# A change to a kernel

A Trainium2 kernel in raw Bass. Each change is traced through the code before it is run; then its result is given, and at the end why.

## The inputs

From the reference program:

~~~python
kernel_name = 'mk_conv_seq_d2_conv_nchw256_r2_d65dff'
~~~

The reference program's inputs, by name, type and shape:

~~~text
x: float32 [16, 128, 32, 32]
L0_conv_gn_scale: float32 [128]
L0_conv_gn_bias: float32 [128]
L0_conv_Wq: float32 [128, 128]
L0_conv_bq: float32 [128]
L0_conv_Wk: float32 [128, 128]
L0_conv_bk: float32 [128]
L0_conv_Wv: float32 [128, 128]
L0_conv_bv: float32 [128]
L0_conv_Wp: float32 [128, 128]
L0_conv_bp: float32 [128]
L1_conv_gn_w: float32 [128]
L1_conv_gn_b: float32 [128]
L1_conv_qkv_w: float32 [384, 128]
L1_conv_qkv_b: float32 [384]
L1_conv_proj_w: float32 [128, 128]
L1_conv_proj_b: float32 [128]
~~~

## The kernel

This version passes the check below. Parts that the changes do not touch are left out, as marked.

~~~python
from contextlib import ExitStack
import math
import concourse.bass as bass
from concourse import mybir
F32 = mybir.dt.float32
F32R = mybir.dt.float32r
ALU = mybir.AluOpType
ACT = mybir.ActivationFunctionType
AX = mybir.AxisListType
C = 128
N = 1024
HALF = 512
KT = N // C
HEADS = 4
DH = C // HEADS
SPLIT = 3 * DH
STEPS = 2 * KT
NVEC = 12
RING = 4
SCALE = 1.0 / math.sqrt(C)
EPS = (1e-6, 1e-5)
WQ, WK, WV, WP = range(4)
GAMMA, BETA, BQ, BK, BV, BP = range(6)
GAPS = 4 * STEPS
MAXES = 2 * KT * HEADS
FIRST = MAXES // 2
def folded(pieces):
    out = []
    for name, arg, offset, *at in pieces:
        for back in range(4):
            here = [g - GAPS * back if g is not None and g // GAPS == back else None for g in at]
            if any(g is not None for g in here):
                out.append((name, arg, offset - back, *here))
    return out
TILE_GAPS, TILE_FIRST = 8, 41
def tile_pieces(t, first):
    return [("score1", (t, 0), 0, first, None, None),
            ("score1", (t, 1), 0, first + 1, None, None),
            ("max1", t, 0, None, None, first + 1),
            ("exp1", t, 0, None, first + 1, None),
            ("rinv", t, 0, None, None, first + 3),
            ("turn", t, 0, first + 3, first + 3, None),
            ("pv1a", t, 0, first + 5, first + 6, None),
            ("pv1b", t, 0, first + 6, None, None)]
BLOCK1 = [(p[0], p[1], -1) + p[3:] for t in range(KT) for p in tile_pieces(t, TILE_FIRST + TILE_GAPS * t)] + [
    ("out", 0, -1, GAPS + 13, None, GAPS + 13), ("out", 1, -1, GAPS + 42, None, GAPS + 43),
]
VALUES = [("pv", n, 0, 8 * n + 11, None, None) for n in range(STEPS // 2)]
MAX_EARLY = (
    19, 25, 27, 27, 28, 35, 36, 36, 38, 43, 44, 47, 51, 53, 53, 57, 59, 60, 64, 65, 66, 67, 67, 68, 69, 71, 76, 77,
    78, 81, 82, 83, 86, 87,
)
MAX_LATE = (
    19, 24, 25, 28, 29, 30, 31, 31, 33, 34, 41, 44, 45, 47, 48, 50, 51, 54, 55, 59, 60, 62, 62, 67, 68, 69, 73, 73,
    74, 79,
)
MAX_AT = sorted([(g, 0) for g in MAX_EARLY] + [(g, 1) for g in MAX_LATE])
EARLY_MAX = [("max", n, 1, g, None, g) for n, (g, late) in enumerate(MAX_AT) if not late]
LATE_MAX = [("max", n, 1, g, None, g) for n, (g, late) in enumerate(MAX_AT) if late]
SHIFTS = [
    ("gather", 0, 1, None, None, 55), ("shift", 0, 1, 58, None, 58), ("gather", 1, 1, None, None, GAPS + 24),
    ("shift", 1, 1, GAPS + 28, None, GAPS + 28),
]
NEXT0 = [
    ("stats0", 0, 2, None, None, 40), ("mean0", 0, 2, 46, None, 46), ("var0", 0, 2, 49, None, 49),
    ("affine0", 0, 2, None, None, 61), ("norm0", 0, 2, None, GAPS + 1, None),
    ("q0", 0, 2, GAPS + 5, GAPS + 5, GAPS + 5), ("q0", 1, 2, GAPS + 5, GAPS + 5, GAPS + 5),
    ("k0", 0, 2, GAPS + 6, GAPS + 6, GAPS + 8), ("k0", 1, 2, GAPS + 7, GAPS + 7, GAPS + 8),
    ("v0", 0, 2, GAPS + 11, GAPS + 11, None), ("v0", 1, 2, GAPS + 20, GAPS + 20, None),
]
CHAIN = [
    ("save", 0, 0, None, 34, None), ("sums", 0, 0, 45, 45, None), ("recip", (0, 0), 0, None, None, 49),
    ("recip", (0, 1), 0, None, None, 52), ("recip", (0, 2), 0, None, None, 54), ("recip", (0, 3), 0, None, None, 57),
    ("proj", 0, 0, 61, None, 61), ("stats1", 0, 0, None, None, 62), ("save", 1, 0, None, GAPS + 2, None),
    ("sums", 1, 0, GAPS + 7, GAPS + 7, None), ("recip", (1, 0), 0, None, None, GAPS + 10),
    ("recip", (1, 1), 0, None, None, GAPS + 11), ("recip", (1, 2), 0, None, None, GAPS + 15),
    ("recip", (1, 3), 0, None, None, GAPS + 15), ("proj", 1, 0, GAPS + 19, None, GAPS + 19),
    ("stats1", 1, 0, None, None, GAPS + 20), ("mean1", 0, 0, GAPS + 22, None, GAPS + 22),
    ("var1", 0, 0, GAPS + 23, None, GAPS + 24), ("affine1", 0, 0, None, None, GAPS + 27),
    ("norm1", 0, 0, None, GAPS + 31, None), ("q1", 0, 0, GAPS + 36, GAPS + 36, GAPS + 37),
    ("q1", 1, 0, GAPS + 36, GAPS + 36, GAPS + 37), ("k1", 0, 0, GAPS + 38, GAPS + 38, GAPS + 39),
    ("k1", 1, 0, GAPS + 38, GAPS + 38, GAPS + 39), ("v1", 0, 0, GAPS + 40, GAPS + 40, None),
    ("v1", 1, 0, GAPS + 41, GAPS + 41, None),
]
ROUND = folded(EARLY_MAX + BLOCK1 + VALUES + CHAIN + NEXT0 + SHIFTS + LATE_MAX)
ADD_THEN = {
    2: (("scale", 1, -1),), 4: (("form", 0, 0),), 6: (("rstd", 1, -1),), 20: (("rstd", 0, 2), ("scale", 0, 0),),
}
HEAD = [
    ("norm0", 0, 0, None, 0, None), ("stats0", 0, 1, None, None, 0),
    ("q0", 0, 0, 1, 1, 1), ("k0", 0, 0, 2, 2, 2), ("mean0", 0, 1, 3, None, 3), ("k0", 1, 0, 4, 4, 4),
    ("q0", 1, 0, 5, 5, 5), ("var0", 0, 1, 6, None, 6),
] + [("max", n, 0, 10 + n, None, 10 + n) for n in range(FIRST)] + [
    ("v0", 0, 0, 18, 18, None), ("v0", 1, 0, 19, 19, None), ("affine0", 0, 1, None, None, 20),
    ("gather", 0, 0, None, None, 10 + FIRST), ("shift", 0, 0, 11 + FIRST, None, 11 + FIRST)]
HEAD_GAPS = 12 + FIRST
FIRST_MAX = [*range(4), *(g for g in range(10, 24) for _ in range(2))]
ROUND_FIRST = [p for p in ROUND if (p[0] not in ("max", "gather", "shift") or p[2]) and p[:3] != ("pv", 0, 0)] + [
    ("pv", 0, 0, 8, None, None)] + [
    ("max", FIRST + n, 0, g, None, g) for n, g in enumerate(FIRST_MAX)] + [
    ("gather", 1, 0, None, None, 24), ("shift", 1, 0, 25, None, 25)]
END_AT = {(KT - 5 + n, -2): g for n, g in enumerate((1, 9, 18, 27, 36))}
END_AT.update({(0, -1): 46, (1, -1): 55})
def end_tile_pieces(t, offset, first):
    return [("score1", (t, 0), offset, first, None, None), ("score1", (t, 1), offset, first + 1, None, None),
            ("max1", t, offset, None, None, first + 1), ("exp1", t, offset, None, first + 1, None),
            ("rinv", t, offset, None, None, first + 3), ("turn", t, offset, first + 4, first + 4, None),
            ("pv1a", t, offset, first + 7, first + 8, None), ("pv1b", t, offset, first + 8, None, None)]
TILE_PIECES = ("score1", "max1", "exp1", "rinv", "turn", "pv1a", "pv1b")
END_PIECES = [("out", 1, -2, 45, None, 45), ("pv", 0, 0, 8, None, None)] + [
    (name, arg, -1, g, g, g) for name, arg, g in (("q1", 0, 38), ("q1", 1, 38), ("k1", 0, 40), ("k1", 1, 40))] + [
    ("v1", 0, -1, 45, 45, None), ("v1", 1, -1, 45, 45, None)]
ROUND_END = [p for p in ROUND if p[0] not in TILE_PIECES and p[:3] not in [q[:3] for q in END_PIECES]] + [
    p for (t, offset), first in END_AT.items() for p in end_tile_pieces(t, offset, first)] + END_PIECES
DIRECT = 2
LAST_TILE, LAST_FIRST, LAST_SPACE = 2, 3, 4
def last_tile_pieces(t, offset, first):
    return [("score1", (t, 0), offset, first, None, None), ("score1", (t, 1), offset, first, None, None),
            ("max1", t, offset, None, None, first), ("exp1", t, offset, None, first + 1, None),
            ("rinv", t, offset, None, None, first + 2), ("turn", t, offset, first + 5, first + 5, None),
            ("pv1a", t, offset, first + 10, first + 10, None), ("pv1b", t, offset, first + 10, None, None)]
def tile_of(piece):
    return piece[1][0] if piece[0] == "score1" else piece[1]
LAST_TILES = [(t, -2) for t in range(LAST_TILE, KT)] + [(t, -1) for t in range(KT)]
LAST_AT = {tile: LAST_FIRST + LAST_SPACE * n for n, tile in enumerate(LAST_TILES)}
LAST_BLOCK1 = [p for tile in LAST_TILES for p in last_tile_pieces(*tile, LAST_AT[tile])]
LAST_CHAIN = [
    ("save", 1, -1, None, 4, None), ("sums", 1, -1, 4, 4, None), ("recip", (1, 0), -1, None, None, 5),
    ("recip", (1, 1), -1, None, None, 5), ("recip", (1, 2), -1, None, None, 8), ("recip", (1, 3), -1, None, None, 8),
    ("proj", 1, -1, 14, None, 14), ("stats1", 1, -1, None, None, 14),
    ("mean1", 0, -1, 16, None, 15), ("var1", 0, -1, 17, None, 16), ("affine1", 0, -1, None, None, 17),
    ("norm1", 0, -1, None, 18, None),
    ("q1", 0, -1, 22, 22, 22), ("q1", 1, -1, 22, 22, 22), ("k1", 0, -1, 24, 24, 24), ("k1", 1, -1, 24, 24, 24),
    ("v1", 0, -1, 34, 34, None), ("v1", 1, -1, 34, 34, None),
]
ROUND_LAST = [p for p in folded(VALUES) if p[2] == -1] + LAST_CHAIN + LAST_BLOCK1 + [
    ("out", 0, -2, LAST_AT[3, -2] + 11, None, LAST_AT[3, -2] + 11),
    ("out", 1, -2, LAST_AT[KT - 1, -2] + 11, None, LAST_AT[KT - 1, -2] + 11),
    ("out", 0, -1, LAST_AT[3, -1] + 11, None, LAST_AT[3, -1] + 11),
    ("out", 1, -1, LAST_AT[KT - 1, -1] + 11, None, LAST_AT[KT - 1, -1] + 11),
]
LAST_GAPS = LAST_AT[KT - 1, -1] + 12
PE, SC, VE = 3, 4, 5
BANKED = {"max": VE, "q0": VE, "k0": VE, "q1": VE, "k1": VE, "v0": SC, "v1": SC, "mean0": VE, "var0": VE, "mean1": VE,
          "var1": VE, "shift": VE, "sums": SC, "proj": VE, "out": VE}
IN_ACC = ("q0", "k0", "q1", "k1")
def rounds_of(images):
    return [("head", 0, HEAD_GAPS)] + [("round", i, GAPS if i < images else LAST_GAPS) for i in range(images + 1)]
def pieces_of(kind, i, engine, gap, images):
    table = (HEAD if kind == "head" else ROUND_FIRST if i == 0 else ROUND_END if i == images - 1
             else ROUND_LAST if i == images else ROUND)
    return [(p[0], p[1], i + p[2]) for p in table if p[engine] == gap and 0 <= i + p[2] < images]
def all_pieces(engine, images):
    out, before = [], 0
    for kind, i, gaps in rounds_of(images):
        out += [(piece, before + gap) for gap in range(gaps) for piece in pieces_of(kind, i, engine, gap, images)]
        before += gaps
    return out
def in_head(piece):
    return head_maximum(piece) or (piece[2] == 0 and piece[0] in ("q0", "k0", "v0"))
def head_maximum(piece):
    return piece[0] == "max" and piece[2] == 0 and piece[1] < FIRST
BANKS = 5
FIRST_PIECES = [(("mean0", 0, 0), -1), (("var0", 0, 0), -1)]
def bank_uses(images):
    back = {VE: dict(all_pieces(VE, images)), SC: dict(all_pieces(SC, images))}
    uses, counts, last, free = {}, [[0, 0] for _ in range(BANKS)], [None] * BANKS, [(-1, 0)] * BANKS
    for piece, _ in FIRST_PIECES + all_pieces(PE, images):
        if piece[0] in BANKED:
            shared = (0, 1, 3, 4) if in_head(piece) else (0, 1)
            in_acc = piece[0] in IN_ACC and piece[1] == 0 and piece != ("k0", 0, 0)
            b = 2 if in_acc else min(shared, key=lambda n: free[n])
            uses[piece] = (b, sum(counts[b]), counts[b][0], counts[b][1], last[b])
            last[b] = BANKED[piece[0]]
            free[b] = (back[last[b]].get(piece, -1), len(uses))
            counts[b][0 if last[b] == VE else 1] += 1
    return uses
def bass_two_attention_blocks(nc, x, weights, vectors, constants, out):
    images = x.shape[0]
    x_dram = x.rearrange("b c h w -> b c (h w)")
    out_dram = out.rearrange("b c h w -> b c (h w)")
    uses = bank_uses(images)
    TWO_SETS = KT * (images - 2) + LAST_TILE
    def bank_of(piece):
        return uses[piece][0]
    def filled(piece):
        return uses[piece][1] + 1
    def given_back(piece):
        return uses[piece][2 if BANKED[piece[0]] == VE else 3] + 1
    def tile_set(j, t):
        return (t - LAST_TILE) % 2 if KT * j + t >= TWO_SETS else 0
    def tiles_before(j, t):
        T = KT * j + t
        return T if T <= TWO_SETS else T - 1
    def block_of(i, half, kt):
        return i * 2 * (KT - 1) + half * (KT - 1) + kt - 1
    def ring_slot(i, half, kt):
        return block_of(i, half, kt) % RING
    with ExitStack() as ctx:
        def sb(name, shape, dt=F32):
            return ctx.enter_context(nc.sbuf_tensor(name, shape, dt))
        def ps(name, shape, dt=F32):
            return ctx.enter_context(nc.psum_tensor(name, shape, dt))
        def sem(name):
            return ctx.enter_context(nc.semaphore(name))
        wts = sb("wts", [C, 8, C])
        vecs = sb("vecs", [C, NVEC])
        consts = sb("consts", [C, 3, C])
        wq_scaled = sb("wq_scaled", [C, 2, C])
        bq_scaled = sb("bq_scaled", [C, 2])
        wp_scaled = sb("wp_scaled", [C, C])
        wv_turned = sb("wv_turned", [C, C])
        wv_proj = sb("wv_proj", [C, C])
        proj_bias = sb("proj_bias", [C, 2])
        ones = sb("ones", [C, DH])
        minus_half = sb("minus_half", [C, 1])
        xin = sb("xin", [C, N])
        x1 = sb("x1", [C, 3, N])
        xh = sb("xh", [C, N])
        part = [sb(n, [C, N], F32R) for n in ("q_hi", "q_lo", "k_hi", "k_lo")]
        part1 = [sb(n, [C, N], F32R) for n in ("q1_hi", "q1_lo", "k1_hi", "k1_lo")]
        qs = sb("q_stack", [C, 3, HEADS, HALF], F32R)
        ks = sb("k_stack", [C, 2, HEADS, N], F32R)
        v0 = sb("v0", [C, 2, KT, C])
        v1 = sb("v1", [C, KT, C])
        probs = sb("probs", [C, RING, HEADS, HALF])
        sum0 = sb("sum0", [C, 2, HEADS, HALF])
        probs1 = sb("probs1", [C, N])
        turned = sb("turned", [C, N])
        mixed1 = sb("mixed1", [C, KT, C])
        mix = sb("mix", [C, N])
        rb = sb("rb", [C, N])
        halfmax = sb("halfmax", [C, HEADS, KT, 2])
        rowmax = sb("rowmax", [C, 2, HEADS * KT // 2])
        neg = sb("neg", [HEADS * KT // 2, C], F32R)
        negmax = sb("negmax", [C, KT])
        rowsum = sb("rowsum", [C, KT])
        rowinv = sb("rowinv", [C, KT])
        stats = [sb(f"stats{b}", [C, 2, 6]) for b in range(2)]
        mv = [sb(f"mv{b}", [C, 2]) for b in range(2)]
        gn = [sb(f"gn{b}", [C, 7]) for b in range(2)]
        DIFF, NEGMEAN, VARIN, VAREPS, RSTD, GAIN, OFFSET = range(7)
        parts_dram = nc.dram_tensor("parts_dram", (4, C, N), F32).ap()
        scores = ps("scores", [C, 3, HALF])
        acc = ps("acc", [C, HALF])
        scores1 = ps("scores1", [C, N])
        banks = [ps(f"bank{b}", [C, HALF]) for b in range(2)] + [acc, scores1[:, 0:HALF], scores1[:, HALF:N]]
# ... lines 248 to 257 left out
        GN_STEPS = 5
# ... lines 259 to 265 left out
        STACK_DMAS = 3
# ... lines 267 to 272 left out
        ADDS = 2 * (KT - 1)
# ... lines 274 to 285 left out
        PREP_PE, PREP_VE = 4, 9
        def w(b, which):
            return wts[:, 4 * b + which, :]
        def vec(b, which):
            return vecs[:, 6 * b + which:6 * b + which + 1]
        identity = consts[:, 0, :]
        def max_of(n):
            return n // FIRST * 4 + n // 4 % 4, n // 16 % 2, n % 4
        def halves(h):
            return slice(HALF * h, HALF * (h + 1))
        def tile(t):
            return slice(C * t, C * (t + 1))
        def head(h):
            return slice(DH * h, DH * (h + 1))
        def score_bank(i, index):
            return scores[:, (4 * STEPS * i + index) % 3, :]
        def q_half(i, half):
            return (2 * i + half) % 3
        def score1_pair(j, t):
            return scores[:, 0:2, :].rearrange("p b n -> p (b n)") if tile_set(j, t) else scores1[:, :]
        def out1(j, t):
            return scores[:, 2, 0:C] if KT * j + t >= TWO_SETS else scores1[:, 0:C]
        def probs1_of(j, t):
            return probs[:, 0, 0:2, :].rearrange("p h n -> p (h n)") if tile_set(j, t) else probs1[:, :]
        def turned_of(j, t):
            return probs[:, 0, 2:4, :].rearrange("p h n -> p (h n)") if tile_set(j, t) else turned[:, :]
        def hi_count(b, which, half, i):
            order = ((0, 0), (1, 0), (1, 1), (0, 1)) if (b, i) == (0, 0) else ((0, 0), (0, 1), (1, 0), (1, 1))
            return 4 * i + order.index((which, half)) + 1
        def has0(i):
            return 0 <= i < images
        block = ctx.enter_context(nc.Block())
        @block.sync
        def _(sp):
# ... lines 320 to 322 left out
            def load_x(i):
                sp.wait_ge(norm_done[0], i)
                sp.dma_start(xin[:, :], x_dram[i]).then_inc(xin_loaded, 16)
            def put_parts(i):
                for n, which in enumerate(("q0", "k0")):
                    sp.wait_ge(hi_done[0], max(hi_count(0, n, half, i) for half in range(2)))
                    sp.dma_start(parts_dram[2 * n], part[2 * n][:, :].bitcast(F32)).then_inc(parts_out[n], 16)
                    for piece in [(which, h, i) for h in range(2)]:
                        sp.wait_ge(bank_free[bank_of(piece)][VE], given_back(piece))
                    sp.dma_start(parts_dram[2 * n + 1], part[2 * n + 1][:, :].bitcast(F32)).then_inc(parts_out[n], 16)
            def stack_queries(i, half):
                sp.wait_ge(parts_out[0], 32 * (i + 1))
                if 2 * i + half >= 3:
                    sp.wait_ge(score_full, 4 * KT * (2 * i + half - 2) + (half == 0))
                for group, k in enumerate((0, 1, 0)):
                    sp.dma_start(qs[DH * group:DH * (group + 1), q_half(i, half), :, :].bitcast(F32),
                                 parts_dram[k][:, halves(half)].rearrange("(h r) n -> r h n", h=HEADS)).then_inc(
                                     stacked_q[half], 16)
            def stack_keys(i, half):
                sp.wait_ge(parts_out[1], 32 * (i + 1))
                for group, k in enumerate((2, 2, 3)):
                    sp.dma_start(ks[DH * group:DH * (group + 1), i % 2, :, halves(half)].bitcast(F32),
                                 parts_dram[k][:, halves(half)].rearrange("(h r) n -> r h n", h=HEADS)).then_inc(
                                     stacked_k[half], 16)
            def load_shift(i, half):
                piece = ("shift", half, i)
                sp.wait_ge(bank_free[bank_of(piece)][VE], given_back(piece))
                sp.dma_start(qs[SPLIT:SPLIT + 1, q_half(i, half), :, :].rearrange(
                    "p h (t n) -> p (h t) n", n=C).bitcast(F32), neg[:, :].bitcast(F32)).then_inc(shift_loaded, 16)
            def store(i, half):
                piece = ("out", half, i)
                sp.wait_ge(bank_free[bank_of(piece)][VE], given_back(piece))
                sp.dma_start(out_dram[i][:, halves(half)], x1[:, i % 3, halves(half)]).then_inc(stored, 16)
# ... lines 356 to 364 left out
            for i in range(images):
                if has0(i + 2):
                    load_x(i + 2)
                if has0(i + 1):
                    put_parts(i + 1)
                    stack_queries(i + 1, 0)
# ... lines 371 to 374 left out
                load_shift(i, 1)
                if has0(i + 1):
                    stack_queries(i + 1, 1)
                if i >= 2:
                    store(i - 2, 1)
                if i >= 2 and has0(i + 1):
                    sp.wait_ge(stored, 32 * (i - 1))
                    sp.dma_start(x1[:, (i + 1) % 3, :], x_dram[i + 1]).then_inc(x1_loaded, 16)
                if has0(i + 1):
                    load_shift(i + 1, 0)
            for i in range(images - 2, images):
# ... lines 386 to 389 left out
        def _(pool):
# ... lines 391 to 394 left out
            def rstd(b, i):
                piece = (f"var{b}", 0, i)
                pool.wait_ge(bank_free[bank_of(piece)][VE], given_back(piece))
                pool.tensor_tensor(gn[b][:, RSTD:RSTD + 1], gn[b][:, VAREPS:VAREPS + 1], minus_half[:, :],
                                   ALU.pow).then_inc(rstd_done[b], 1)
            def form_x1(i):
                pool.wait_ge(x1_loaded, 16 * max(i + 1, 3))
                pool.tensor_scalar(x1[:, i % 3, :], x1[:, i % 3, :], math.sqrt(0.5), proj_bias[:, 0:1], ALU.mult,
                                   ALU.add).then_inc(x1_formed, 1)
            def scale(half, i):
                pool.wait_ge(recip_done, 4 * (2 * i + half + 1))
                pool.wait_ge(saved, 2 * i + half + 1)
                pool.tensor_tensor(mix[:, halves(half)], mix[:, halves(half)], rb[:, halves(half)],
                                   ALU.mult).then_inc(scaled, 1)
            def add(i, half, kt, two):
                pool.wait_ge(exp_done, 4 * (STEPS * i + KT * half + kt) + 2 * two + 2)
                total = sum0[:, half, 2 * two:2 * two + 2, :]
                if kt == 1:
                    pool.wait_ge(pv_done, STEPS * i + KT * half + 1)
                else:
                    pool.wait_ge(added[two], block_of(i, half, kt))
                pool.tensor_tensor(total, total, probs[:, ring_slot(i, half, kt), 2 * two:2 * two + 2, :],
                                   ALU.add).then_inc(added[two], 1)
# ... lines 418 to 423 left out
            for i in range(images):
                for n in range(2 * ADDS - (2 * DIRECT if i == images - 1 else 0)):
                    half, kt, two = n // ADDS, n // 2 % (KT - 1) + 1, n % 2
                    add(i, half, kt, two)
                    for piece, arg, offset in ADD_THEN.get(n, ()):
                        if has0(i + offset):
                            if piece == "form":
                                form_x1(i + offset)
                            elif piece == "scale":
                                scale(arg, i + offset)
                            else:
                                rstd(arg, i + offset)
            scale(1, images - 1)
            rstd(1, images - 1)
        @block.scalar
        def _(act):
            def exp(i, index):
                n, h = divmod(index, 4)
                half, kt = divmod(n, KT)
                if h == 0 and kt == 0:
                    if i:
                        piece = ("sums", half, i - 1)
                        act.wait_ge(bank_full[bank_of(piece)], filled(piece))
                elif h == 0 and block_of(i, half, kt) >= RING:
                    before = block_of(i, half, kt) - RING
                    bi, rest = divmod(before, 2 * (KT - 1))
# ... lines 450 to 455 left out
            def save(i, half):
                act.wait_ge(pv_done, STEPS * i + KT * (half + 1))
                if i:
                    piece = ("proj", half, i - 1)
                    act.wait_ge(bank_full[bank_of(piece)], filled(piece))
                act.copy(mix[:, halves(half)], acc[:, :]).then_inc(saved, 1)
            def exp1(j, t):
                act.wait_ge(negmax_done, KT * j + t + 1)
                if KT * j + t:
                    act.wait_ge(turned_full, tiles_before(j, t))
                act.activation(probs1_of(j, t), score1_pair(j, t), ACT.Exp, bias=negmax[:, t:t + 1],
                               accum_out=rowsum[:, t:t + 1]).then_inc(exp1_done, 1)
            def evict(j, t):
                act.wait_ge(turned_full, KT * j + t + 1)
                if KT * j + t:
                    act.wait_ge(pv1_done, tiles_before(j, t))
                act.copy(turned_of(j, t), score1_pair(j, t)).then_inc(evicted, 1)
            def oevict(j, t):
                act.wait_ge(pv1_done, KT * j + t + 1)
                act.wait_ge(rinv_done, KT * j + t + 1)
                if j:
                    before = ("out", t // 4, j - 1)
                    act.wait_ge(bank_full[bank_of(before)], filled(before))
                act.activation(mixed1[:, t, :], out1(j, t), ACT.Identity,
                               scale=rowinv[:, t:t + 1]).then_inc(oevicted, 1)
            def norm(b, i):
                act.wait_ge(affine_done[b], i + 1)
                if b == 0 and i == 1:
                    act.wait_ge(xin_loaded, 16 * (i + 1))
                before = ("v1", 1, i - 3) if b == 0 else ("v0", 1, min(i + 2, images - 1))
                if before[2] >= 0:
                    act.wait_ge(bank_full[bank_of(before)], filled(before))
# ... lines 488 to 493 left out
            def high(b, which, half, i):
                piece = ("qk"[which] + str(b), half, i)
                p = bank_of(piece)
                act.wait_ge(bank_full[p], filled(piece))
                if (which, half) == (0, 0) and i and b == 0:
                    if i == 1:
                        act.wait_ge(rowmax_done, 1)
                    for stacked in (*stacked_q, *stacked_k):
                        act.wait_ge(stacked, 16 * STACK_DMAS * i)
                elif (which, half) == (0, 0) and i:
                    act.wait_ge(score1_full, 2 * KT * i)
                bias = bq_scaled[:, b:b + 1] if which == 0 else vec(b, BK)
                act.activation((part, part1)[b][2 * which][:, halves(half)], banks[p][:, :], ACT.Identity,
                               bias=bias).then_inc(hi_done[b], 1)
            def value(b, half, i):
                piece = (f"v{b}", half, i)
                p = bank_of(piece)
                act.wait_ge(bank_full[p], filled(piece))
                if b == 0 and half == 0 and i >= 2:
                    act.wait_ge(pv_done, STEPS * (i - 1))
                if b == 1 and half == 0 and i:
                    act.wait_ge(pv1_done, KT * i)
                dst = v0[:, i % 2, :, :] if b == 0 else v1[:, :, :]
                act.copy(dst[:, 4 * half:4 * half + 4, :].rearrange("p t n -> p (t n)"),
                         banks[p][:, :]).then_inc(bank_free[p][SC], 1)
            def row_sums(i, half):
                piece = ("sums", half, i)
                p = bank_of(piece)
                act.wait_ge(bank_full[p], filled(piece))
                if i:
                    act.wait_ge(scaled, 2 * i + half - 1)
                act.copy(rb[:, halves(half)], banks[p][:, :]).then_inc(bank_free[p][SC], 1)
# ... lines 526 to 530 left out
            for kind, i, gaps in rounds_of(images):
                for gap in range(gaps):
                    if kind == "round" and has0(i):
                        exp(i, gap)
                    for name, arg, img in pieces_of(kind, i, SC, gap, images):
                        if name == "turn":
                            evict(img, arg)
                        elif name == "pv1a":
                            oevict(img, arg)
                        elif name == "exp1":
                            exp1(img, arg)
                        elif name == "save":
                            save(img, arg)
                        elif name in ("norm0", "norm1"):
                            norm(int(name[-1]), img)
                        elif name in ("q0", "q1", "k0", "k1"):
                            high(int(name[-1]), "qk".index(name[0]), arg, img)
                        elif name in ("v0", "v1"):
                            value(int(name[-1]), arg, img)
                        elif name == "sums":
                            row_sums(img, arg)
        @block.vector
        def _(dve):
            def col(b, n):
                return gn[b][:, n:n + 1]
# ... lines 556 to 566 left out
            def group_mean(b, i):
                piece = (f"mean{b}", 0, i)
                p = bank_of(piece)
                dve.wait_ge(bank_full[p], filled(piece))
                dve.tensor_tensor(col(b, DIFF), mv[b][:, 0:1], banks[p][:, 0:1], ALU.subtract)
                dve.tensor_scalar(col(b, NEGMEAN), banks[p][:, 0:1], -1.0, None,
                                  ALU.mult).then_inc(bank_free[p][VE], 1)
                dve.wait_ge(bank_free[p][VE], given_back(piece))
                dve.tensor_scalar(col(b, VARIN), col(b, DIFF), col(b, DIFF), mv[b][:, 1:2], ALU.mult,
                                  ALU.add).then_inc(gn_step[b], 1)
            def group_var(b, i):
                piece = (f"var{b}", 0, i)
                p = bank_of(piece)
                dve.wait_ge(bank_full[p], filled(piece))
                dve.tensor_scalar(col(b, VAREPS), banks[p][:, 0:1], EPS[b], None,
                                  ALU.add).then_inc(bank_free[p][VE], 1)
            def affine(b, i):
                dve.wait_ge(rstd_done[b], i + 1)
                dve.tensor_scalar(col(b, GAIN), col(b, RSTD), vec(b, GAMMA), None, ALU.mult).then_inc(gn_step[b], 1)
                dve.wait_ge(gn_step[b], GN_STEPS * (i + 1))
                dve.tensor_scalar(col(b, OFFSET), col(b, NEGMEAN), col(b, GAIN), vec(b, BETA), ALU.mult,
                                  ALU.add).then_inc(affine_done[b], 1)
            def low(b, which, half, i):
                piece = ("qk"[which] + str(b), half, i)
                p = bank_of(piece)
                hi, lo = (part, part1)[b][2 * which:2 * which + 2]
                dve.wait_ge(hi_done[b], hi_count(b, which, half, i))
                bias = bq_scaled[:, b:b + 1] if which == 0 else vec(b, BK)
                dve.scalar_tensor_tensor(out=lo[:, halves(half)], in0=banks[p][:, :], scalar=bias,
                                         in1=hi[:, halves(half)].bitcast(F32), op0=ALU.add,
                                         op1=ALU.subtract).then_inc(bank_free[p][VE], 1)
            def maximum(n, i):
                piece = ("max", n, i)
                p = bank_of(piece)
                t, half, h = max_of(n)
                dve.wait_ge(bank_full[p], filled(piece))
                dve.tensor_reduce(halfmax[:, h, t, half:half + 1], banks[p][:, :], AX.X,
                                  ALU.max).then_inc(bank_free[p][VE], 1)
            def gather(half, i):
                for n in range(2):
                    piece = ("max", FIRST * (half + 1) - 1 - n, i)
                    dve.wait_ge(bank_free[bank_of(piece)][VE], given_back(piece))
                tiles = slice(KT // 2 * half, KT // 2 * (half + 1))
                dve.tensor_reduce(rowmax[:, half, :].rearrange("p (h t) -> p h t", h=HEADS),
                                  halfmax[:, :, tiles, :], AX.X, ALU.max).then_inc(rowmax_done, 1)
            def shift(half, i):
                piece = ("shift", half, i)
                p = bank_of(piece)
                dve.wait_ge(bank_full[p], filled(piece))
                if 2 * i + half:
                    dve.wait_ge(shift_loaded, 16 * (2 * i + half))
                dve.tensor_scalar(neg[:, :], banks[p][0:HEADS * KT // 2, 0:C], -1.0, None,
                                  ALU.mult).then_inc(bank_free[p][VE], 1)
            def recip(half, quarter, i):
                if quarter == 0:
                    piece = ("sums", half, i)
                    dve.wait_ge(bank_free[bank_of(piece)][SC], given_back(piece))
                cut = rb[:, HALF * half + C * quarter:HALF * half + C * (quarter + 1)]
                dve.reciprocal(cut, cut).then_inc(recip_done, 1)
            def residual(half, i):
                piece = ("proj", half, i)
                p = bank_of(piece)
                dve.wait_ge(bank_full[p], filled(piece))
                dve.wait_ge(x1_formed, i + 1)
                res = x1[:, i % 3, halves(half)]
                dve.tensor_tensor(res, banks[p][:, :], res, ALU.add).then_inc(bank_free[p][VE], 1)
            def max1(j, t):
                dve.wait_ge(score1_full, 2 * (KT * j + t + 1))
                dve.tensor_reduce(negmax[:, t:t + 1], score1_pair(j, t), AX.X, ALU.max,
                                  negate=True).then_inc(negmax_done, 1)
            def rinv(j, t):
                dve.wait_ge(exp1_done, KT * j + t + 1)
                dve.reciprocal(rowinv[:, t:t + 1], rowsum[:, t:t + 1]).then_inc(rinv_done, 1)
            def output(half, j):
                piece = ("out", half, j)
                p = bank_of(piece)
                dve.wait_ge(bank_full[p], filled(piece))
                res = x1[:, j % 3, halves(half)]
                dve.scalar_tensor_tensor(out=res, in0=banks[p][:, :], scalar=proj_bias[:, 1:2], in1=res,
                                         op0=ALU.add, op1=ALU.add).then_inc(bank_free[p][VE], 1)
            half_stats(0, 0, 0)
            half_stats(0, 1, 0)
            dve.wait_ge(const_loaded, 48)
            group_mean(0, 0)
            for b in range(2):
                dve.tensor_scalar(wq_scaled[:, b, :], w(b, WQ), SCALE, None, ALU.mult).then_inc(prep_ve, 1)
                dve.tensor_scalar(bq_scaled[:, b:b + 1], vec(b, BQ), SCALE, None, ALU.mult).then_inc(prep_ve, 1)
            group_var(0, 0)
            dve.tensor_scalar(wp_scaled[:, :], w(0, WP), math.sqrt(0.5), None, ALU.mult).then_inc(prep_ve, 1)
            dve.wait_ge(prep_pe, 3)
            dve.tensor_copy(wv_turned[:, :], scores1[:, 0:C]).then_inc(prep_ve, 1)
            dve.tensor_scalar(proj_bias[:, 0:1], acc[:, 0:1], vec(0, BP), math.sqrt(0.5), ALU.add,
                              ALU.mult).then_inc(prep_ve, 1)
            dve.tensor_scalar(proj_bias[:, 1:2], scores[:, 0, 0:1], vec(1, BP), None, ALU.add).then_inc(prep_ve, 1)
            affine(0, 0)
            dve.wait_ge(prep_pe, 4)
            dve.tensor_copy(wv_proj[:, :], scores1[:, HALF:HALF + C]).then_inc(prep_ve, 1)
            for kind, i, gaps in rounds_of(images):
                for gap in range(gaps):
                    for name, arg, img in pieces_of(kind, i, VE, gap, images):
                        if name == "max":
                            maximum(arg, img)
                        elif name == "stats0":
                            half_stats(0, 0, img)
                            half_stats(0, 1, img)
                        elif name == "stats1":
                            half_stats(1, arg, img)
                        elif name in ("mean0", "mean1"):
                            group_mean(int(name[-1]), img)
                        elif name in ("var0", "var1"):
                            group_var(int(name[-1]), img)
                        elif name in ("affine0", "affine1"):
                            affine(int(name[-1]), img)
                        elif name in ("q0", "q1", "k0", "k1"):
                            low(int(name[-1]), "qk".index(name[0]), arg, img)
                        elif name == "gather":
                            gather(arg, img)
                        elif name == "shift":
                            shift(arg, img)
                        elif name == "recip":
                            recip(*arg, img)
                        elif name == "proj":
                            residual(arg, img)
                        elif name == "max1":
                            max1(img, arg)
                        elif name == "rinv":
                            rinv(img, arg)
                        elif name == "out":
                            output(arg, img)
        @block.tensor
        def _(pe):
            def score(i, index):
                n, h = divmod(index, 4)
                half, kt = divmod(n, KT)
                if i == 0 and index == 0:
                    pe.wait_ge(prep_pool, 3)
                if kt == 0 and h == 0:
                    pe.wait_ge(shift_loaded, 16 * (2 * i + half + 1))
                    pe.wait_ge(stacked_q[half], 16 * STACK_DMAS * (i + 1))
                    for keys in range(2):
                        pe.wait_ge(stacked_k[keys], 16 * STACK_DMAS * (i + 1))
                if 4 * STEPS * i + index >= 3:
                    pe.wait_ge(exp_done, 4 * STEPS * i + index - 2)
                pe.matmul(score_bank(i, index), ks[0:SPLIT + 1, i % 2, h, tile(kt)],
                          qs[0:SPLIT + 1, q_half(i, half), h, :], start=True, stop=True).then_inc(score_full, 1)
            def pv(i, n):
                half, kt = divmod(n, KT)
                if n == 0:
                    piece = ("v0", 1, i)
                    pe.wait_ge(bank_free[bank_of(piece)][SC], given_back(piece))
                if kt == 0:
                    if 2 * i + half:
                        pe.wait_ge(saved, 2 * i + half)
                    piece = ("k0", 0, i + 1) if half == 0 else ("k1", 0, i - 1)
                    if has0(piece[2]):
                        pe.wait_ge(bank_free[2][VE], given_back(piece))
                pe.wait_ge(exp_done, 4 * (STEPS * i + n + 1))
                for h in range(HEADS):
                    src = sum0[:, half, h, :] if kt == 0 else probs[:, ring_slot(i, half, kt), h, :]
                    mm = pe.matmul(acc[head(h), :], v0[:, i % 2, kt, head(h)], src, start=kt == 0, stop=kt == KT - 1,
                                   tile_position=(0, DH * h))
                mm.then_inc(pv_done, 1)
            def score1(j, t, half):
                if t == 0 and half == 0:
                    for piece in [(which, h, j) for which in ("q1", "k1") for h in range(2)]:
                        pe.wait_ge(bank_free[bank_of(piece)][VE], given_back(piece))
                    if j == 0:
                        for n in range(FIRST):
                            pe.wait_ge(bank_free[bank_of(("max", n, 0))][VE], given_back(("max", n, 0)))
                T = KT * j + t
                if half == 0 and T == TWO_SETS + 1:
                    pe.wait_ge(exp_done, 4 * STEPS * images)
                elif half == 0 and T:
                    pe.wait_ge(oevicted if T <= TWO_SETS else evicted, tiles_before(j, t))
                q_hi, q_lo, k_hi, k_lo = part1
                dst = score1_pair(j, t)[:, halves(half)]
                pe.matmul(dst, q_hi[:, tile(t)], k_hi[:, halves(half)], start=True, stop=False)
                pe.matmul(dst, q_hi[:, tile(t)], k_lo[:, halves(half)], start=False, stop=False)
                pe.matmul(dst, q_lo[:, tile(t)], k_hi[:, halves(half)], start=False,
                          stop=True).then_inc(score1_full, 1)
            def turn(j, t):
                pe.wait_ge(exp1_done, KT * j + t + 1)
                for kt in range(KT):
                    mm = pe.transpose(score1_pair(j, t)[:, tile(kt)], probs1_of(j, t)[:, tile(kt)], identity)
                mm.then_inc(turned_full, 1)
            def pv1(j, t, part_of):
                if part_of == 0:
                    if t == 0:
                        before = ("v1", 1, j)
                        pe.wait_ge(bank_free[bank_of(before)][SC], given_back(before))
                    pe.wait_ge(evicted, KT * j + t + 1)
                    if KT * j + t > TWO_SETS:
                        pe.wait_ge(oevicted, KT * j + t)
                for kt in range(4 * part_of, 4 * part_of + 4):
                    mm = pe.matmul(out1(j, t), turned_of(j, t)[:, tile(kt)], v1[:, kt, :], start=kt == 0,
                                   stop=kt == KT - 1)
                if part_of == 1:
                    mm.then_inc(pv1_done, 1)
            def work(piece):
                name, arg, i = piece
                p, n, by_ve, by_sc, last = uses[piece]
                if n:
                    pe.wait_ge(bank_free[p][last], by_ve if last == VE else by_sc)
                if p == 2 and (name == "q1" or i):
                    pe.wait_ge(saved, 2 * (i - 1) if name[-1] == "0" else min(2 * i + 3, 2 * images))
                dst = banks[p]
                b = int(name[-1]) if name[-1] in "01" else 0
                if name == "max":
                    t, half, h = max_of(arg)
                    if head_maximum(piece):
                        if arg in (0, FIRST // 2):
                            for part_of in (("q0", 0, 0), ("k0", half, 0)):
                                pe.wait_ge(bank_free[bank_of(part_of)][VE], given_back(part_of))
                        for n, (q, k) in enumerate(((0, 2), (0, 3), (1, 2))):
                            mm = pe.matmul(dst[:, :], part[q][head(h), tile(t)], part[k][head(h), halves(half)],
                                           start=n == 0, stop=n == 2, tile_position=(DH * h, 0))
                        mm.then_inc(bank_full[p], 1)
                        return
                    if arg % FIRST == 0:
                        pe.wait_ge(stacked_q[arg // FIRST], 16 * STACK_DMAS * (i + 1))
                    if arg in (0, FIRST // 2) or (arg, i) == (FIRST, 0):
                        pe.wait_ge(stacked_k[half], 16 * STACK_DMAS * (i + 1))
                    mm = pe.matmul(dst[:, :], qs[0:SPLIT, q_half(i, arg // FIRST), h, tile(t % 4)],
                                   ks[0:SPLIT, i % 2, h, halves(half)], start=True, stop=True)
                elif name[0] in "qk":
                    pe.wait_ge(norm_done[b], i + 1)
                    weight = wq_scaled[:, b, :] if name[0] == "q" else w(b, WK)
                    mm = pe.matmul(dst[:, :], weight, xh[:, halves(arg)], start=True, stop=True)
                elif name in ("v0", "v1"):
                    weight = w(0, WV) if b == 0 else wv_proj[:, :]
                    for t in range(4):
                        mm = pe.matmul(dst[:, tile(t)], xh[:, tile(4 * arg + t)], weight, start=True, stop=True)
                elif name in ("mean0", "mean1"):
                    pe.wait_ge(gn_step[b], GN_STEPS * i + 3)
                    mm = pe.matmul(dst[:, 0:1], consts[:, 1 + b, :], mv[b][:, 0:1], start=True, stop=True)
                elif name in ("var0", "var1"):
                    pe.wait_ge(gn_step[b], GN_STEPS * i + 4)
                    mm = pe.matmul(dst[:, 0:1], consts[:, 1 + b, :], gn[b][:, VARIN:VARIN + 1], start=True, stop=True)
                elif name == "shift":
                    pe.wait_ge(rowmax_done, 2 * i + arg + 1)
                    mm = pe.transpose(dst[0:HEADS * KT // 2, 0:C], rowmax[:, arg, :], identity)
                elif name == "sums":
                    direct = range(KT - DIRECT, KT) if (i, arg) == (images - 1, 1) else ()
                    for two in range(2):
                        pe.wait_ge(added[two], (KT - 1) * (2 * i + arg + 1) - len(direct))
                    for kt in (0, *direct):
                        for h in range(HEADS):
                            src = probs[:, ring_slot(i, arg, kt), h, :] if kt else sum0[:, arg, h, :]
                            mm = pe.matmul(dst[head(h), :], ones[:, :], src, start=kt == 0,
                                           stop=kt == (direct[-1] if direct else 0), tile_position=(0, DH * h))
                elif name == "proj":
                    pe.wait_ge(scaled, 2 * i + arg + 1)
                    mm = pe.matmul(dst[:, :], wp_scaled[:, :], mix[:, halves(arg)], start=True, stop=True)
                elif name == "out":
                    pe.wait_ge(oevicted, KT * i + 4 * (arg + 1))
                    for t in range(4):
                        mm = pe.transpose(dst[:, tile(t)], mixed1[:, 4 * arg + t, :], identity)
                mm.then_inc(bank_full[p], 1)
            pe.wait_ge(const_loaded, 48)
            work(("mean0", 0, 0))
            pe.matmul(acc[:, 0:1], w(0, WP), vec(0, BV), start=True, stop=True).then_inc(prep_pe, 1)
            pe.matmul(scores[:, 0, 0:1], w(1, WP), vec(1, BV), start=True, stop=True).then_inc(prep_pe, 1)
            pe.transpose(scores1[:, 0:C], w(1, WV), identity).then_inc(prep_pe, 1)
            work(("var0", 0, 0))
            pe.wait_ge(prep_ve, 6)
            pe.matmul(scores1[:, HALF:HALF + C], wv_turned[:, :], w(1, WP), start=True, stop=True).then_inc(prep_pe, 1)
            pe.wait_ge(prep_ve, PREP_VE)
            for kind, i, gaps in rounds_of(images):
                for gap in range(gaps):
                    if kind == "round" and has0(i):
                        score(i, gap)
                    for piece in pieces_of(kind, i, PE, gap, images):
                        name, arg, img = piece
                        if name == "pv":
                            pv(img, 2 * arg)
                            pv(img, 2 * arg + 1)
                        elif name == "score1":
                            score1(img, *arg)
                        elif name in ("pv1a", "pv1b"):
                            pv1(img, arg, "ab".index(name[-1]))
                        elif name == "turn":
                            turn(img, arg)
                        else:
                            work(piece)
def kernel(**inputs):
    import numpy as np
    import concourse.bacc as bacc
    from concourse.bass_utils import run_bass_kernel_spmd as run
    a = {k: np.ascontiguousarray(v) for k, v in inputs.items()}
    wq1, wk1, wv1 = a["L1_conv_qkv_w"].reshape(3, C, C)
    weights = np.ascontiguousarray(np.stack(
        [a["L0_conv_Wq"], a["L0_conv_Wk"], a["L0_conv_Wv"], a["L0_conv_Wp"],
         wq1.T, wk1.T, wv1.T, a["L1_conv_proj_w"].T], axis=1))
    bq1, bk1, bv1 = a["L1_conv_qkv_b"].reshape(3, C)
    vectors = np.ascontiguousarray(np.stack(
        [a["L0_conv_gn_scale"], a["L0_conv_gn_bias"], a["L0_conv_bq"], a["L0_conv_bk"], a["L0_conv_bv"],
         a["L0_conv_bp"], a["L1_conv_gn_w"], a["L1_conv_gn_b"], bq1, bk1, bv1, a["L1_conv_proj_b"]], axis=1))
    channel = np.arange(C)
    constants = np.stack(
        [np.eye(C)] + [(channel[:, None] // g == channel[None, :] // g) / g for g in (C // 32, C // 8)],
        axis=1).astype(np.float32)
    arrays = {"x_dram": a["x"], "weights_dram": weights, "vectors_dram": vectors,
              "constants_dram": np.ascontiguousarray(constants)}
    nc = bacc.Bacc("TRN2", target_bir_lowering=False, num_devices=1)
    args = [nc.dram_tensor(n, v.shape, mybir.dt.from_np(v.dtype), kind="ExternalInput").ap() for n, v in arrays.items()]
    out = nc.dram_tensor("out_0_dram", a["x"].shape, F32, kind="ExternalOutput").ap()
    bass_two_attention_blocks(nc, *args, out)
    return run(nc, [arrays], core_ids=[0]).results[0]["out_0_dram"]
~~~

## The check

Each version is built for the chip and then run in the instruction-level simulator with its race detector on. The run must end, and the outputs must be finite and agree with the reference within bounds. A version can fail by a data race, a semaphore race, a deadlock, NaN or inf, wrong values, a read of memory that it has not written, or a refusal by the build. The simulator fills memory that was never written with NaN and refuses most reads of bytes that still belong to an earlier tile.

## Change 1, to the kernel above

~~~diff
--- before.py
+++ after.py
@@ -96,24 +96,23 @@
 HEAD_GAPS = 12 + FIRST
 FIRST_MAX = [*range(4), *(g for g in range(10, 24) for _ in range(2))]
 ROUND_FIRST = [p for p in ROUND if (p[0] not in ("max", "gather", "shift") or p[2]) and p[:3] != ("pv", 0, 0)] + [
-    ("pv", 0, 0, 8, None, None)] + [
+    ("pv_a", 0, 0, 5, None, None), ("pv_b", 0, 0, 11, None, None)] + [
     ("max", FIRST + n, 0, g, None, g) for n, g in enumerate(FIRST_MAX)] + [
     ("gather", 1, 0, None, None, 24), ("shift", 1, 0, 25, None, 25)]
-END_AT = {(KT - 5 + n, -2): g for n, g in enumerate((1, 9, 18, 27, 36))}
-END_AT.update({(0, -1): 46, (1, -1): 55})
 def end_tile_pieces(t, offset, first):
     return [("score1", (t, 0), offset, first, None, None), ("score1", (t, 1), offset, first + 1, None, None),
             ("max1", t, offset, None, None, first + 1), ("exp1", t, offset, None, first + 1, None),
             ("rinv", t, offset, None, None, first + 3), ("turn", t, offset, first + 4, first + 4, None),
-            ("pv1a", t, offset, first + 7, first + 8, None), ("pv1b", t, offset, first + 8, None, None)]
+            ("pv1a", t, offset, first + 6, first + 7, None), ("pv1b", t, offset, first + 7, None, None)]
+END_AT = {(n % KT, n // KT - 2): TILE_FIRST + TILE_GAPS * n - GAPS for n in range(3, 3 + KT)}
 TILE_PIECES = ("score1", "max1", "exp1", "rinv", "turn", "pv1a", "pv1b")
-END_PIECES = [("out", 1, -2, 45, None, 45), ("pv", 0, 0, 8, None, None)] + [
-    (name, arg, -1, g, g, g) for name, arg, g in (("q1", 0, 38), ("q1", 1, 38), ("k1", 0, 40), ("k1", 1, 40))] + [
-    ("v1", 0, -1, 45, 45, None), ("v1", 1, -1, 45, 45, None)]
-ROUND_END = [p for p in ROUND if p[0] not in TILE_PIECES and p[:3] not in [q[:3] for q in END_PIECES]] + [
-    p for (t, offset), first in END_AT.items() for p in end_tile_pieces(t, offset, first)] + END_PIECES
+END_PIECES = [("out", 0, -2, 16, None, 16), ("pv_a", 0, 0, 5, None, None), ("pv_b", 0, 0, 11, None, None),
+              ("affine1", 0, -1, None, None, 30), ("norm1", 0, -1, None, 33, None)]
+ROUND_END = [p for p in ROUND if p[0] not in TILE_PIECES and p[:3] != ("pv", 0, 0)
+             and p[:3] not in [q[:3] for q in END_PIECES]] + END_PIECES
+END_TILES = folded([p for (t, offset), first in END_AT.items() for p in end_tile_pieces(t, offset, first)])
 DIRECT = 2
-LAST_TILE, LAST_FIRST, LAST_SPACE = 2, 3, 4
+LAST_TILE, LAST_FIRST, LAST_SPACE = 3, 3, 4
 def last_tile_pieces(t, offset, first):
     return [("score1", (t, 0), offset, first, None, None), ("score1", (t, 1), offset, first, None, None),
             ("max1", t, offset, None, None, first), ("exp1", t, offset, None, first + 1, None),
@@ -122,7 +121,7 @@
 def tile_of(piece):
     return piece[1][0] if piece[0] == "score1" else piece[1]
 LAST_TILES = [(t, -2) for t in range(LAST_TILE, KT)] + [(t, -1) for t in range(KT)]
-LAST_AT = {tile: LAST_FIRST + LAST_SPACE * n for n, tile in enumerate(LAST_TILES)}
+LAST_AT = {tile: LAST_FIRST + LAST_SPACE * n + 3 * (tile[1] == -1) for n, tile in enumerate(LAST_TILES)}
 LAST_BLOCK1 = [p for tile in LAST_TILES for p in last_tile_pieces(*tile, LAST_AT[tile])]
 LAST_CHAIN = [
     ("save", 1, -1, None, 4, None), ("sums", 1, -1, 4, 4, None), ("recip", (1, 0), -1, None, None, 5),
@@ -130,10 +129,12 @@
     ("proj", 1, -1, 14, None, 14), ("stats1", 1, -1, None, None, 14),
     ("mean1", 0, -1, 16, None, 15), ("var1", 0, -1, 17, None, 16), ("affine1", 0, -1, None, None, 17),
     ("norm1", 0, -1, None, 18, None),
-    ("q1", 0, -1, 22, 22, 22), ("q1", 1, -1, 22, 22, 22), ("k1", 0, -1, 24, 24, 24), ("k1", 1, -1, 24, 24, 24),
+    ("q1", 0, -1, 20, 20, 20), ("q1", 1, -1, 20, 20, 20), ("k1", 0, -1, 22, 22, 22), ("k1", 1, -1, 22, 22, 22),
     ("v1", 0, -1, 34, 34, None), ("v1", 1, -1, 34, 34, None),
 ]
-ROUND_LAST = [p for p in folded(VALUES) if p[2] == -1] + LAST_CHAIN + LAST_BLOCK1 + [
+LATER = [p for p in END_TILES if p[2] == -2 and tile_of(p) < LAST_TILE]
+ROUND_END += [p for p in END_TILES if p not in LATER]
+ROUND_LAST = LATER + [p for p in folded(VALUES) if p[2] == -1] + LAST_CHAIN + LAST_BLOCK1 + [
     ("out", 0, -2, LAST_AT[3, -2] + 11, None, LAST_AT[3, -2] + 11),
     ("out", 1, -2, LAST_AT[KT - 1, -2] + 11, None, LAST_AT[KT - 1, -2] + 11),
     ("out", 0, -1, LAST_AT[3, -1] + 11, None, LAST_AT[3, -1] + 11),
@@ -161,6 +162,7 @@
 def head_maximum(piece):
     return piece[0] == "max" and piece[2] == 0 and piece[1] < FIRST
 BANKS = 5
+NOT_IN_ACC = (("k0", 0, 0), ("q0", 0, 1), ("k0", 0, 1))
 FIRST_PIECES = [(("mean0", 0, 0), -1), (("var0", 0, 0), -1)]
 def bank_uses(images):
     back = {VE: dict(all_pieces(VE, images)), SC: dict(all_pieces(SC, images))}
@@ -168,7 +170,7 @@
     for piece, _ in FIRST_PIECES + all_pieces(PE, images):
         if piece[0] in BANKED:
             shared = (0, 1, 3, 4) if in_head(piece) else (0, 1)
-            in_acc = piece[0] in IN_ACC and piece[1] == 0 and piece != ("k0", 0, 0)
+            in_acc = piece[0] in IN_ACC and piece[1] == 0 and piece not in NOT_IN_ACC
             b = 2 if in_acc else min(shared, key=lambda n: free[n])
             uses[piece] = (b, sum(counts[b]), counts[b][0], counts[b][1], last[b])
             last[b] = BANKED[piece[0]]
@@ -718,7 +720,7 @@
                     if 2 * i + half:
                         pe.wait_ge(saved, 2 * i + half)
                     piece = ("k0", 0, i + 1) if half == 0 else ("k1", 0, i - 1)
-                    if has0(piece[2]):
+                    if has0(piece[2]) and piece not in NOT_IN_ACC:
                         pe.wait_ge(bank_free[2][VE], given_back(piece))
                 pe.wait_ge(exp_done, 4 * (STEPS * i + n + 1))
                 for h in range(HEADS):
@@ -837,8 +839,9 @@
                         score(i, gap)
                     for piece in pieces_of(kind, i, PE, gap, images):
                         name, arg, img = piece
-                        if name == "pv":
+                        if name in ("pv", "pv_a"):
                             pv(img, 2 * arg)
+                        if name in ("pv", "pv_b"):
                             pv(img, 2 * arg + 1)
                         elif name == "score1":
                             score1(img, *arg)
@@ -846,7 +849,7 @@
                             pv1(img, arg, "ab".index(name[-1]))
                         elif name == "turn":
                             turn(img, arg)
-                        else:
+                        elif name in BANKED:
                             work(piece)
 def kernel(**inputs):
     import numpy as np
~~~

### Trace

1. Hunks in order.
 - ROUND_FIRST: `pv` 0 becomes `pv_a` at PE gap 5 and `pv_b` at 11 (bank `acc`, `pv_done`).
 - END tiles: PE and ACT gaps move (`turned_full`, `evicted`, `pv1_done`, `oevicted`). END_PIECES: `out` 0 at 16, `affine1` 30, `norm1` 33.
 - LAST_TILE is 3, so TWO_SETS and `tile_set` shift; tiles of the last image get +3 in LAST_AT.
 - LAST_CHAIN: q1 at 20, k1 at 22. LATER carries overflow pieces into ROUND_LAST.
 - NOT_IN_ACC moves `q0`/`k0` half 0 of image 1 from bank 2 to banks 0/1, and drops one wait in `pv`.
 - PE dispatch: `pv_a`, `pv_b`, and `elif name in BANKED`.

2. Dispatch. For `pv_a`, the first `if` runs step 0; the second chain matches nothing, and BANKED lacks the name, so no `work`. `pv_b` runs step 1. Plain `pv` still runs both. Neither `pv` name is in BANKED, so `bank_uses` ignores them. Each step is issued once and `pv_done` keeps its order: `pv` 7 of image i-1 sits at gap 3, before 5.

3. ROUND_FIRST, `pv(0,0)` at gap 5. It skips `pe.wait_ge(bank_free[2][VE], given_back(piece))` for ("k0",0,1). Does that expose the earlier user of acc, q0(0,0)? Head maxima 0 and 16 make PE wait for `given_back(("q0",0,0))`, and `low` follows `high` through `hi_done`, so both readers of acc finished before. The `proj_bias` read of acc is covered by `pe.wait_ge(prep_ve, PREP_VE)`. `exp_done` 4 comes from ACT gaps 0 to 3. The write is ordered.

4. The moved pieces. Table order at gap 5 is q0(0,1), q0(1,1), then `pv_a`; k0 follows at 6 and 7. FIRST_MAX leaves gaps 4 to 9 without maxima, so the bank waits of both q0 pieces are only for maxima released by VE gap 3. k0(0,1) at PE 6 waits for VE `low` at gap 5, which needs ACT `high` at 5, which needs PE 5: no cycle. `high` for image 1 also waits for `stacked` 48, whose first issues lie partly in left-out SP lines; that wait is unchanged. k0 releases come at VE 8, maxima resume at PE 10. VE order q0, q0, k0, k0 equals PE order, so each bank's count matches. `high`, `low` and `put_parts` all use `bank_of`, so they follow the move.

5. Next use of acc: q0(0,2) in round 1, gap 5. Its bank-2 predecessor is now q0(0,0), long released; the pv results between are protected by `saved` 2, set by `save(0,1)` at ACT gap 2 after PE gap 3. In ROUND_END, `pv_a` at 5 waits `saved` 2i, given at ACT 2; image `images` does not exist, so no q0 shares the gap.

6. ROUND_END tiles. END_AT runs n = 3..10: (3,-2) at 1, (4) 9, (5) 17, (6) 25, (7) 33, (0,-1) 41, (1) 49, (2) 57. The preceding ordinary round places tiles 0, 1, 2 at 41, 49, 57 with the last piece at 63, so nothing is lost or repeated. For one tile: `turn` on PE first+4, `evict` ACT first+4, pv1a PE first+6, pv1b PE and `oevict` ACT first+7; the next `score1` at first+8 needs that `oevicted`. No ACT wait of these tile pieces looks past a PE gap of its own number.

7. Overflow of tile (2,-1), first 57: pv1a PE 63; its ACT piece and pv1b fold to offset -2, gap 0. LATER selects exactly these (`tile_of(p) < 3`); in round `images` offset -2 is the same image images-2. PE pv1b and ACT `oevict` both run at gap 0, before `score1` of tile 3 at gap 3, which waits `oevicted` T.

8. Could v1 be overwritten while tile (7,-2) reads it? `value` at ACT 40 waits `pv1_done` 8·(images-2). PE gap 40 issues v1 half 0 first, then pv1b, which waits for nothing itself. ACT receives it in the same gap; `oevict` follows at ACT 40, and `out` 1 at PE 42 finds all eight. `out` 0 at 16 needs tile 3, evicted at ACT 8.

9. Norm chain in END: var1 VE 24, Pool `rstd` after add 6, affine1 VE 30, norm1 ACT 33, q1 PE 36. `high(1)` needs `score1_full` 16·(images-2), and tile 7's halves are at PE 33 and 34. Pool stalling at add 6 leaves adds up to kt 3 done, enough for exp through kt 7 of that half. norm's hidden lines are unchanged; nothing printed cycles.

10. Last round. TWO_SETS = 8(images-2)+3. Sets go tile 3→0, 4→1, 5→0, 6→1, 7→0, then (0-3)%2 = 1: alternation continues. Tile 4 (T0+1) writes `scores` banks 0,1 at PE 7 after `exp_done` complete. Its exp1 overwrites `probs` slot 0: sums (gap 4) and pv 7 (gap 3) precede that `score1` on PE, and the Trainium skill's TensorE page says matmuls complete in program order, so `score1_full` covers the reads. Pool's reads precede through `added`, which sums awaited.

11. LAST_AT: 3,7,11,15,19, then 26..54; LAST_GAPS 66. q1 at 20: `high` waits for score1 of tile 7, PE 19, which itself waits only on tile 5's `evicted` (ACT 16). norm1 ACT 18 depends on VE 17, PE 17; mean1 VE 15 waits PE 16, listed ahead of `turn`. k1 VE 22, then `score1(0,-1)` at 26. v1 at 34 needs pv1 of tile 7 at 29; pv1 of (0,-1) is at 36. `out` 0 moves to 14 after ACT 13: banks at 14 are proj then out on both PE and VE, so mean1 and var1 reuse them in order. `out` 1 of the last image at 65 fits under 66.

12. Weighing. No new buffer, shape or semaphore appears, and each moved piece keeps a producer ahead of its waiter. The riskiest access is `pv(0,0)` on acc without its k0 wait; the head maxima's wait on q0(0,0) closes it. Remaining doubt is the left-out exp and SP lines. The forecast is a pass.

Verdict before the run: it passes the check (chance of passing: 85 in 100).

### Result

The version passed the check.

## Why change 1 passed

A near version deadlocked:

~~~text
DeadlockException: Deadlock detected!
simulate(): machine quiescent with 19 timeline(s) still parked — deadlock:
  core 0 I-10837: parked on SemWait { wait: SyncWait { sync_type: semaphore, id: 148, ant_name: Some("score1_full"), wait_mode: sem_ge_imm, wait_value: Some(242), wait_reg: None }, receive_overhead_ns: 7 }
  core 0 I-21211: parked on SemWait { wait: SyncWait { sync_type: semaphore, id: 116, ant_name: Some("bank_free_ve2"), wait_mode: sem_ge_imm, wait_value: Some(61), wait_reg: None }, receive_overhead_ns: 12 }
[cut]
~~~

From that version to this one:

~~~diff
--- before.py
+++ after.py
@@ -122,5 +122,5 @@
     return piece[1][0] if piece[0] == "score1" else piece[1]
 LAST_TILES = [(t, -2) for t in range(LAST_TILE, KT)] + [(t, -1) for t in range(KT)]
-LAST_AT = {tile: LAST_FIRST + LAST_SPACE * n for n, tile in enumerate(LAST_TILES)}
+LAST_AT = {tile: LAST_FIRST + LAST_SPACE * n + 3 * (tile[1] == -1) for n, tile in enumerate(LAST_TILES)}
 LAST_BLOCK1 = [p for tile in LAST_TILES for p in last_tile_pieces(*tile, LAST_AT[tile])]
 LAST_CHAIN = [
@@ -130,5 +130,5 @@
     ("mean1", 0, -1, 16, None, 15), ("var1", 0, -1, 17, None, 16), ("affine1", 0, -1, None, None, 17),
     ("norm1", 0, -1, None, 18, None),
-    ("q1", 0, -1, 22, 22, 22), ("q1", 1, -1, 22, 22, 22), ("k1", 0, -1, 24, 24, 24), ("k1", 1, -1, 24, 24, 24),
+    ("q1", 0, -1, 20, 20, 20), ("q1", 1, -1, 20, 20, 20), ("k1", 0, -1, 22, 22, 22), ("k1", 1, -1, 22, 22, 22),
     ("v1", 0, -1, 34, 34, None), ("v1", 1, -1, 34, 34, None),
 ]
~~~

The weakest place is the PE order in the last round. `score1(j, 0, 0)` waits for `given_back` of both q1 and both k1 pieces, and PE itself issues the matmuls that lead to those increments. They must therefore come earlier in PE's own stream; that rule follows from the code.

LAST_TILE 3 leaves five tiles before ("tile 0", -1), so without an offset that tile sits at 3 + 4·5 = 23. The near version had k1 at 24: PE stopped at 23 on a release that needed its own gap 24. Here `3 * (tile[1] == -1)` moves the tile to 26 and k1 moves to 22. The `3 * (tile[1] == -1)` line alone would restore the order (not run). In the earlier kernel LAST_TILE 2 put the tile at 27, behind k1 at 24.

The message fits. score1_full 242 = 2·(120 + 1) is `max1` of T = 120, tile 0 of image 15, so there are 16 images. Bank 2 takes 4·16 − 3 = 61 pieces, the last being k1 half 0 of image 15, so bank_free_ve2 ≥ 61 is likely that `score1`, I-21211, with I-10837 likely `max1`. The other 17 timelines are cut.

On a chip. No chip run of this version is shown, and a pass in the simulator leaves that open.

The trace in hindsight. The forecast was right. Step 11 decided it: "k1 VE 22, then `score1(0,-1)` at 26" is the order that the near version lacked, though the step did not quote the wait in `score1` that makes the order necessary. Step 12 put the greatest risk at `pv(0,0)` on `acc`; the near failure lay elsewhere. Steps 4, 9 and 12 leaned on left-out lines (`exp`, `norm`, part of SP's queue) and said so; the pass settles those doubts for the simulator only.

To carry over. When a gap table is retimed, check for each wait whose release depends on work that the same engine issues that this work comes earlier in the engine's own stream, especially for the first tile of an image after a count such as LAST_TILE changes.
